# A change to a kernel

A Trainium2 kernel in raw Bass. Each change is traced through the code before it is run; then its result is given, and at the end why.

## The inputs

From the reference program:

~~~python
kernel_name = 'mk_decoder_postln_d1_seqx_r8_7f679b'
~~~

The reference program's inputs, by name, type and shape:

~~~text
x: float32 [16, 64, 256]
ctx_2048: float32 [16, 64, 256]
L0_attn_Wq: float32 [256, 256]
L0_attn_Wk: float32 [256, 256]
L0_attn_Wv: float32 [256, 256]
L0_attn_Wo: float32 [256, 256]
L0_xattn_Wq: float32 [64, 64]
L0_xattn_bq: float32 [64]
L0_xattn_Wk: float32 [64, 64]
L0_xattn_bk: float32 [64]
L0_xattn_Wv: float32 [64, 64]
L0_xattn_bv: float32 [64]
L0_xattn_Wo: float32 [64, 64]
L0_xattn_bo: float32 [64]
L0_ffn_rms_weight: float32 [256]
L0_ffn_router_w: float32 [256, 8]
L0_ffn_w_gate: float32 [8, 256, 128]
L0_ffn_w_up: float32 [8, 256, 128]
L0_ffn_w_down: float32 [8, 128, 256]
L0_ffn_sw_gate: float32 [256, 128]
L0_ffn_sw_up: float32 [256, 128]
L0_ffn_sw_down: float32 [128, 256]
~~~

## The kernel

This version passes the check below. Parts that the changes do not touch are left out, as marked.

~~~python
from contextlib import ExitStack
import numpy as np
import concourse.bass as bass
from concourse import mybir
F32 = mybir.dt.float32
F32R = mybir.dt.float32r
ALU = mybir.AluOpType
ACT = mybir.ActivationFunctionType
AX = mybir.AxisListType
P = 128
B, C, D = 16, 64, 256
NTOK = B * C
NPAIR = B // 2
H, HD = 16, 16
XH, XD = 8, 8
NE, F = 8, 128
LN_EPS, RMS_EPS = 1e-5, 1e-6
XROW = 32
MAXROW = 24
CREDIT = 32
def done(n):
    return n + 1 + CREDIT
def free(n, depth):
    return n + 1 + CREDIT - depth
# ... lines 25 to 52 left out
def build(nc, I, out):
    _, CAT, _ = constant_block()
    ncon = max(v[1] for v in CAT.values())
    ctx = ExitStack()
    with ctx:
        def sb(name, shape, dt=F32):
            return ctx.enter_context(nc.sbuf_tensor("b_" + name, shape, dt))
        def sem(name):
            return ctx.enter_context(nc.semaphore(name))
        bank = ctx.enter_context(nc.psum_tensor("bank", [P, 8, 512], F32))
        con = sb("con", [P, ncon])
        K = lambda k: con[:, CAT[k][0]:CAT[k][1]]
# ... lines 65 to 68 left out
        xw = sb("xw", [P, 5, P])
        xwo = sb("xwo", [P, 2, C])
        xb = sb("xb", [P, 5])
        bvb = sb("bvb", [P, 4 * C])
        rmsw = sb("rmsw", [P, D])
        rw = sb("rw", [P, 2, P])
        rw_r = sb("rw_r", [P, 2, 2, P], F32R)
# ... lines 76 to 85 left out
        roped = sb("roped", [P, 2, D])
        hilo = sb("hilo", [P, 2, 2, 2, D], F32R)
        cst = sb("cst", [P, D])
        vst = sb("vst", [P, 2, 2, 2, XH, XROW])
        nmax = sb("nmax", [P, 2, 2, 2, 4])
        mrow = sb("mrow", [4, 2, 2, D], F32R)
        ld_x, ld_w, ld_xn, ld_c, ld_f = sem("ld_x"), sem("ld_w"), sem("ld_xn"), sem("ld_c"), sem("ld_f")
        ld_ctx, ld_f2 = sem("ld_ctx"), sem("ld_f2")
        zeroed = sem("zeroed")
        vbd_zero = sem("vbd_zero")
        consts_ready = sem("consts_ready")
        p0_mm, p0_act, p0_dve = sem("p0_mm"), sem("p0_act"), sem("p0_dve")
        credit = {}
        def dsem(name):
            credit[name] = sem(name)
            return credit[name]
# ... lines 102 to 120 left out
        f_wtp, f_wT, f_wb = dsem("f_wtp"), dsem("f_wT"), dsem("f_wb")
        f_wrow = [sem("f_wrow0"), sem("f_wrow1")]
        f_whi, f_wlo, f_ahi, f_alo = dsem("f_whi"), dsem("f_wlo"), dsem("f_ahi"), dsem("f_alo")
        f_gu, f_silu, f_prod, f_act, f_dn = dsem("f_gu"), dsem("f_silu"), dsem("f_prod"), dsem("f_act"), dsem("f_dn")
        f_var, f_rstd, f_o, st_out = dsem("f_var"), dsem("f_rstd"), dsem("f_o"), sem("st_out")
        rw_ready = sem("rw_ready")
        credited = sem("credited")
        scopeA = ctx.enter_context(ExitStack())
        def sbA(name, shape, dt=F32):
            return scopeA.enter_context(nc.sbuf_tensor("a_" + name, shape, dt))
        QT = sbA("QT", [P, 2, NTOK])
        KT = sbA("KT", [P, 2, NTOK])
        V = sbA("V", [P, NPAIR, D])
        wo = sbA("wo", [P, 2, D])
        qst, kst = sbA("qst", [P, 2, 2, P]), sbA("kst", [P, 2, 2, P])
# ... lines 136 to 140 left out
        on = sbA("on", [P, 2, 2, 8, HD])
        ot = sbA("ot", [P, 2, 2, 2, C])
        scope0 = scopeA.enter_context(ExitStack())
        xT = scope0.enter_context(nc.sbuf_tensor("p_xT", [P, 2, NTOK], F32))
        wqkv = scope0.enter_context(nc.sbuf_tensor("p_wqkv", [P, 3, 2, D], F32))
        sel = scope0.enter_context(nc.sbuf_tensor("p_sel", [P, 16, P], F32))
        scope0.close()
        qm, km = sbA("qm", [P, 2, 2, 8, P]), sbA("km", [P, 2, 2, 8, P])
        scopeA.close()
        hT = sb("hT", [P, 2, 2, NTOK], F32R)
        wgu = sb("wgu", [P, NE + 1, 2, 2, F])
        wdn = sb("wdn", [P, NE + 1, D])
        scopeX = ctx.enter_context(ExitStack())
        def sbX(name, shape, dt=F32):
            return scopeX.enter_context(nc.sbuf_tensor("x_" + name, shape, dt))
# ... lines 156 to 165 left out
        def sbF(name, shape, dt=F32):
            return scopeF.enter_context(nc.sbuf_tensor("f_" + name, shape, dt))
        kflat = kmx[:].rearrange("p s h k -> p (s h k)")
        WE = 4 * F + D
# ... lines 170 to 192 left out
        class Chain:
            def __init__(self, eng, s):
                self.eng, self.s, self.base, self.k = eng, s, 0, 0
            def __call__(self, ins):
                self.k += 1
                ins.then_inc(self.s, 1)
                self.eng.wait_ge(self.s, self.base + self.k)
            def loop(self, it, first, per):
                self.start = self.base
                self.base = self.start + self.k_before + (it - first) * per
                self.k = 0
        def looped(eng, chain, lo, hi, body):
            start = chain.base + chain.k
            per = [0]
# ... lines 207 to 212 left out
        cur = {}
        def steps(eng, chain, step, unroll, first, lo, hi, last):
            for n in range(first, unroll * lo):
                step(n, n)
            start = chain.base + chain.k if chain else 0
            with eng.Fori(lo, hi) as j:
                cur["half"] = 2 * j
                if chain:
                    chain.base, chain.k = start + (j - lo) * step.links, 0
                for k in range(unroll):
                    step(unroll * j + k, k)
                if chain:
                    assert chain.k == step.links, chain.k
            if chain:
                chain.base, chain.k = start + (hi - lo) * step.links, 0
            for n in range(unroll * hi, last + 1):
                step(n, n)
        def valid(k, m, off, count=B):
            return (not isinstance(m, int)) or 0 <= m + off < count
        def all_steps(eng, chain, a_step, x_step, x_first, f_first):
            steps(eng, chain, a_step, 2, -2, 1, NPAIR // 2 - 1, NPAIR - 1)
            x_first()
            x_step(-4, -4)
            x_step(-3, -3)
            a_step(NPAIR, NPAIR)
            x_step(-2, -2)
            a_step(NPAIR + 1, NPAIR + 1)
            x_step(-1, -1)
            steps(eng, chain, x_step, 4, 0, 1, B // 4 - 1, B)
            f_first()
            for m in range(B + 1, B + 4):
                x_step(m, m)
        def pair_of(m, k, off):
            if isinstance(m, int):
                return (m + off) // 2
            return cur["half"] + (k + off) // 2
        def valid_pair(m, k, off):
            return (not isinstance(m, int)) or 0 <= m + off < B
        def wait_km_staged(eng, m, k):
            if not isinstance(m, int) or m >= 0:
                for hp in range(2):
                    wait_km(eng, m, k, hp)
        def wait_mrow_free(eng, m, k, gr):
            s = ((k - 2) % 4) * 2 + gr
            if isinstance(m, int):
                if m >= 2:
                    eng.wait_ge(x_mrow[s], 16 * ((m - 2) // 4 + 1))
            else:
                eng.wait_ge(x_mrow[s], (m - k) * 4 + 16 * ((k - 2) // 4 + 1))
        def evac_phase0(eng, copy, s, parity):
            for n in range(parity, 12, 2):
                eng.wait_ge(p0_mm, n + 1)
                if n < 8:
                    w, gr, hf = n // 4, (n // 2) % 2, n % 2
                    ins = copy((QT, KT)[w][:, gr, 512 * hf:512 * hf + 512], bank[:, n, :])
                else:
                    v = n - 8
                    ins = copy(V[:, 2 * v:2 * v + 2, :].rearrange("p a d -> p (a d)"), bank[:, n % 8, :])
                ins.then_inc(s, 1)
        def expert(ei):
            return NE if ei == 0 else ei - 1
        def order(i):
            return expert(i // 2), i % 2
        NI = 2 * (NE + 1)
        GU = (3, 5)
        ACC = (0, 1, 2, 7)
        def pair_floor(m, k):
            return m // 2 if isinstance(m, int) else cur["half"] + k // 2
        def pair_floor2(m, k):
            return (m + 2) // 2 if isinstance(m, int) else cur["half"] + (k + 2) // 2
        def wait_km(eng, m, k, hp):
            if isinstance(m, int):
                eng.wait_ge(x_km[k % 4][hp], 32 * (m // 4 + 1))
            else:
                eng.wait_ge(x_km[k % 4][hp], (m - k) * 8 + 32 * (k // 4 + 1))
        def wait_mrow(eng, m, k, gr):
            s = (k % 4) * 2 + gr
            if isinstance(m, int):
                eng.wait_ge(x_mrow[s], 16 * (m // 4 + 1))
            else:
                eng.wait_ge(x_mrow[s], (m - k) * 4 + 16 * (k // 4 + 1))
        def s2_tile(m, k, t):
            return (m, k, t - 2) if t >= 2 else (m - 1, k - 1, t + 6)
        block = ctx.enter_context(nc.Block())
        @block.sync
        def _(sp):
            sp.dma_start(xT[:, :, 0:512], I["xT"].rearrange("(c p) t -> p c t", p=P)[:, :, 0:512]).then_inc(ld_x, 16)
            sp.dma_start(wqkv[:], I["wqkv"]).then_inc(ld_w, 16)
            sp.dma_start(xT[:, :, 512:1024], I["xT"].rearrange("(c p) t -> p c t", p=P)[:, :, 512:1024]).then_inc(ld_x, 16)
            sp.dma_start(con[:, :], I["con"]).then_inc(ld_c, 16)
            sp.dma_start(sel[:].rearrange("p a b -> p (a b)"), I["sel"]).then_inc(ld_c, 16)
            sp.dma_start(wo[:], I["wo"]).then_inc(ld_xn, 16)
            sp.dma_start(x_sb[:], I["x"].rearrange("(n p) d -> p n d", p=P)).then_inc(ld_xn, 16)
            sp.dma_start(cx[:], I["ctx"].rearrange("(n p) d -> p n d", p=P)).then_inc(ld_ctx, 16)
            for o, name in ((xw, "xw"), (xwo, "xwo"), (xb, "xb")):
                sp.dma_start(o[:], I[name]).then_inc(ld_ctx, 16)
            sp.dma_start(bvb[:], I["xbv"].rearrange("(o n) -> o n", o=1).to_broadcast((P, 4 * C))).then_inc(ld_ctx, 16)
            sp.dma_start(rmsw[:], I["rms"].rearrange("(o n) -> o n", o=1).to_broadcast((P, D))).then_inc(ld_f, 16)
            sp.dma_start(rw[:], I["rw"]).then_inc(ld_f, 16)
            def x_step(m, k):
                if valid(k, m, 0):
                    sp.wait_ge(x_mte, done(2 * m + 1))
                    dst = qx[MAXROW:MAXROW + 3 * XROW + 1:XROW, k % 4, 1, :].bitcast(F32)
                    sp.dma_start(dst, mrow[:, k % 2, 1, :].bitcast(F32)).then_inc(x_mrow[(k % 4) * 2 + 1], 16)
                if valid(k, m, 2):
                    sp.wait_ge(x_stack[1], done(m + 2))
                    sp.wait_ge(x_s2, free(8 * (m + 2) + 7, 32))
                    for j in range(4):
                        r = slice(XROW * j, XROW * j + XROW)
                        sp.dma_start(kmx[r, (k + 2) % 4, j::4, :].bitcast(F32),
                                     kstage[r, k % 2, :, :].bitcast(F32)).then_inc(x_km[(k + 2) % 4][j // 2], 16)
                if valid(k, m, 1):
                    sp.wait_ge(x_mte, done(2 * (m + 1)))
                    dst = qx[MAXROW:MAXROW + 3 * XROW + 1:XROW, (k + 1) % 4, 0, :].bitcast(F32)
                    sp.dma_start(dst, mrow[:, (k + 1) % 2, 0, :].bitcast(F32)).then_inc(x_mrow[((k + 1) % 4) * 2], 16)
            def a_step(n, k):
                if n == NPAIR + 1:
                    sp.wait_ge(a_x1, done(NPAIR - 1))
                    for o, name in ((wgu, "wgu"), (wdn, "wdn")):
                        sp.dma_start(o[:], I[name]).then_inc(ld_f2, 16)
            for n in (-3, -2):
                x_step(n, n)
            a_step(NPAIR + 1, NPAIR + 1)
            x_step(-1, -1)
            steps(sp, None, x_step, 4, 0, 1, B // 4 - 1, B)
            sp.wait_ge(f_wT, done(0))
            for e in range(NE):
                sp.wait_ge(f_wb, free(e, 2))
                sp.dma_start(wrow[:, e % 2, :], wT[e:e + 1, :]).then_inc(f_wrow[e % 2], 16)
            for t in range(NPAIR):
                sp.wait_ge(f_o, done(t))
                sp.dma_start(out.rearrange("(n p) d -> p n d", p=P)[:, t, :], fy[:, t, :]).then_inc(st_out, 16)
            sp.wait_ge(st_out, 16 * NPAIR)
        @block.gpsimd
        def _(pool):
# ... lines 348 to 355 left out
            g.memset(half[:, 3:4], 1.0 / D)
            g.memset(kmx[:].bitcast(F32), 0.0).then_inc(zeroed, 1)
            link(g.memset(vst[:], 0.0))
            g.memset(vst[:, :, :, :, :, XD:XD + 1], 1.0).then_inc(zeroed, 1)
            pool.wait_ge(ld_c, 32)
            pool.wait_ge(consts_ready, 1)
            pool.wait_ge(p0_act, 6)
            pool.wait_ge(p0_dve, 6)
            def rstd_of(v, eps_col, o, w):
                link(g.tensor_tensor(o, v, half[:, eps_col:eps_col + 1].to_broadcast((P, w)), ALU.add))
                return g.tensor_tensor(o, o, half[:, 0:1].to_broadcast((P, w)), ALU.pow)
            def a_step(n, k):
                if valid(k, n, 1, NPAIR):
                    u = (k + 1) % 2
                    pool.wait_ge(a_s2, free(n + 1, 2))
                    for gr in range(2):
                        g.tensor_tensor(qm[:, u, gr],
                                        QT[:, gr, bass.ds((n + 1) * P, P)].rearrange("p (o t) -> p o t", o=1).to_broadcast((P, 8, P)),
                                        K("headmask").rearrange("p (h o) -> p h o", o=1).to_broadcast((P, 8, P)),
                                        ALU.mult).then_inc(a_qm, 1)
                if valid(k, n, -2, NPAIR):
                    u = k % 2
                    pool.wait_ge(a_var, done(n - 2))
                    rstd_of(mv[:, u, 1:2], 1, rstd[:, u:u + 1], 1).then_inc(a_rstd, 1)
                if valid(k, n, 2, NPAIR):
                    u = k % 2
                    pool.wait_ge(a_s1, free(n + 2, 2))
                    g.tensor_tensor(km[:, u, 1],
                                    KT[:, 1, bass.ds((n + 2) * P, P)].rearrange("p (o t) -> p o t", o=1).to_broadcast((P, 8, P)),
                                    K("headmask").rearrange("p (h o) -> p h o", o=1).to_broadcast((P, 8, P)),
                                    ALU.mult).then_inc(a_km[1], 1)
            a_step.links = 2
            def x_step(m, k):
                if k % 2 and valid_pair(m, k, 3):
                    n = pair_of(m, k, 3)
                    for w in range(2):
                        pool.wait_ge(x_ropes, done(2 * n + w))
                        pool.wait_ge(x_lo, free(2 * n + w, 2))
                        g.tensor_tensor(roped[:, w], rope[:, w, 0], rope[:, w, 1], ALU.add).then_inc(x_roped, 1)
                    for w in range(2):
                        pool.wait_ge(x_hi, done(2 * n + w))
                        g.tensor_tensor(hilo[:, ((k + 3) // 2) % 2, w, 1], roped[:, w], hilo[:, ((k + 3) // 2) % 2, w, 0].bitcast(F32),
                                        ALU.subtract).then_inc(x_lo, 1)
                if k % 2 == 0 and valid_pair(m, k, -4):
                    n = pair_of(m, k, -4)
                    pool.wait_ge(x_var, done(n))
                    rstd_of(mv[:, 0, 1:2], 1, rstd[:, 0:1], 1).then_inc(x_rstd, 1)
                if k % 2 == 0 and valid_pair(m, k, -4):
                    n, u = pair_of(m, k, -4), ((k - 4) // 2) % 2
                    pool.wait_ge(x_sq, done(n))
                    link(g.tensor_tensor(ms[:, u:u + 1], ms[:, u:u + 1], half[:, 3:4], ALU.mult))
                    rstd_of(ms[:, u:u + 1], 2, rr[:, u:u + 1], 1).then_inc(x_rr, 1)
            x_step.links = 2 + 4
            def split_weights(ei):
                pool.wait_ge(f_whi, done(ei))
                e = expert(ei)
                g.tensor_tensor(w_r[:, ei % 2, 1, 0:4 * F], wgu[:, e].rearrange("p u c f -> p (u c f)"),
                                w_r[:, ei % 2, 0, 0:4 * F].bitcast(F32), ALU.subtract)
                g.tensor_tensor(w_r[:, ei % 2, 1, 4 * F:WE], wdn[:, e], w_r[:, ei % 2, 0, 4 * F:WE].bitcast(F32),
                                ALU.subtract).then_inc(f_wlo, 1)
            all_steps(pool, link, a_step, x_step, lambda: None, lambda: split_weights(0))
            for ei in range(1, NE + 1):
                e = expert(ei)
                split_weights(ei)
                pool.wait_ge(f_wrow[e % 2], 16 * (e // 2 + 1))
                pool.wait_ge(f_act, free(2 * e + 3, 4))
                g.partition_broadcast(wb[:, e % 2, :], wrow[0:1, e % 2, :]).then_inc(f_wb, 1)
            for hf in range(2):
                pool.wait_ge(f_var, done(4 * hf + 3))
                t = slice(4 * hf, 4 * hf + 4)
                rstd_of(fmv[:, t, 1], 1, frstd[:, t], 4).then_inc(f_rstd, 1)
        @block.scalar
        def _(sc):
            a = nc.scalar
            link = Chain(sc, act_link)
            evac_phase0(sc, lambda o, i: a.copy(o, i), p0_act, 0)
            sc.wait_ge(p0_dve, 6)
            sc.wait_ge(p0_act, 6)
            sc.wait_ge(vbd_zero, 1)
            sc.wait_ge(credited, 1)
            def a_step(n, k):
                if valid(k, n, 0, NPAIR):
                    u = k % 2
                    sc.wait_ge(a_pv, free(n, 2))
                    for b in range(2):
                        t = slice(64 * b, 64 * b + 64)
                        last = a.copy(vbd[t, u, :, b, 0:HD], V[t, bass.ds(n, 1), :].rearrange("p o (h d) -> p (o h) d", h=H))
                    last.then_inc(a_vbd, 1)
                    sc.wait_ge(a_s2, done(n))
                    a.activation(pt[:, u].rearrange("p h q -> p (h q)"), bank[:, 2:4, :].rearrange("p a b -> p (a b)"),
                                 ACT.Exp, scale=float(HD) ** -0.5).then_inc(a_pt, 1)
                if valid(k, n, 2, NPAIR):
                    u, tok = k % 2, bass.ds((n + 2) * P, P)
                    sc.wait_ge(a_s2, free(n + 2, 2))
                    a.copy(qst[:, u], QT[:, :, tok]).then_inc(a_st, 1)
                    a.copy(kst[:, u], KT[:, :, tok]).then_inc(a_st, 1)
                if valid(k, n, -1, NPAIR):
                    u = (k - 1) % 2
                    sc.wait_ge(a_t, done(n - 1))
                    sc.wait_ge(a_y, free(n - 1, 2))
                    a.copy(ot[:, u].rearrange("p h b q -> p b h q"),
                           bank[:, 5, 0:256].rearrange("p (b h q) -> p b h q", b=2, h=2)).then_inc(a_ot, 1)
            def evac_m(m, k, gr):
                sc.wait_ge(x_mt, done(2 * m + gr))
                wait_mrow_free(sc, m, k, gr)
                a.copy(mrow[:, k % 2, gr, :], bank[0:4, 2, 0:256]).then_inc(x_mte, 1)
            def x_step(m, k):
                for t in range(8):
                    mb, kb, tb = s2_tile(m, k, t)
                    if valid(kb, mb, 0):
                        i = 8 * mb + tb
                        sc.wait_ge(x_s2, done(i))
                        if tb % 4 == 0:
                            sc.wait_ge(x_pv, free(2 * mb + tb // 4, 2))
                        a.activation(px[:, tb // 4, tb % 4].rearrange("p c q -> p (c q)"), bank[:, 5 + t % 2, :], ACT.Exp,
                                     scale=float(XD) ** -0.5).then_inc(x_exp, 1)
                    if t == 1 and valid(k, m, 0):
                        evac_m(m, k, 1)
                    if t == 2 and valid(k, m, 2):
                        sc.wait_ge(x_spread[1], done(m + 2))
                        wait_km_staged(sc, m, k)
                        a.activation(kstage[:, k % 2], bank[:, 1, :].rearrange("p (g q) -> p g q", g=2),
                                     ACT.Identity, bias=K("onescol")).then_inc(x_stack[1], 1)
                    if t == 3 and valid(k, m, 2):
                        sc.wait_ge(x_spread[0], done(m + 2))
                        sc.wait_ge(x_s2, free(8 * (m + 2) + 7, 32))
                        a.copy(qx[:, (k + 2) % 4], bank[:, 0, :].rearrange("p (g q) -> p g q", g=2)).then_inc(x_stack[0], 1)
                    if t == 0 and k % 2 and valid(k, m, 1):
                        n = pair_of(m, k, 1)
                        sc.wait_ge(x_v, free(n, 1))
                        a.copy(cst[:], cx[:, bass.ds(n, 1), :].rearrange("p o d -> p (o d)")).then_inc(x_cst, 1)
                    if t == 7 and k % 2 and valid_pair(m, k, 3):
                        n = pair_of(m, k, 3)
                        for w in range(2):
                            sc.wait_ge(x_roped, done(2 * n + w))
                            sc.wait_ge(x_spread[w], free(2 * n + 1, 4))
                            a.copy(hilo[:, ((k + 3) // 2) % 2, w, 0], roped[:, w]).then_inc(x_hi, 1)
                    if t == 5 and valid(k, m, 1):
                        evac_m(m + 1, k + 1, 0)
                    if t == 5 and k % 2 == 0 and valid_pair(m, k, -4):
                        n, u = pair_of(m, k, -4), ((k - 4) // 2) % 2
                        sc.wait_ge(x_x2, done(n))
                        if not (isinstance(n, int) and n == 0):
                            sc.wait_ge(x_sq, free(n, 1))
                        sc.wait_ge(x_rr, free(n, 2))
                        a.activation(sq[:], x_sb[:, bass.ds(n, 1), :].rearrange("p o d -> p (o d)"), ACT.Square,
                                     accum_out=ms[:, u:u + 1]).then_inc(x_sq, 1)
                    if t == 6 and k % 2 and valid_pair(m, k, -5):
                        n = pair_of(m, k, -5)
                        sc.wait_ge(x_ht, done(n))
                        a.copy(hT[:, 0, :, bass.ds(n * P, P)], bank[:, 0, 0:D].rearrange("p (c t) -> p c t", c=2)).then_inc(x_hhi, 1)
            def split_weights(ei):
                e = expert(ei)
                sc.wait_ge(f_dn, free(2 * ei + 1, 4))
                a.copy(w_r[:, ei % 2, 0, 0:4 * F], wgu[:, e].rearrange("p u c f -> p (u c f)"))
                a.copy(w_r[:, ei % 2, 0, 4 * F:WE], wdn[:, e]).then_inc(f_whi, 1)
            def x_first():
                sc.wait_ge(ld_ctx, 16 * 5)
            def f_first():
                sc.wait_ge(x_s2, done(8 * B - 1))
                sc.wait_ge(ld_f2, 32)
                split_weights(0)
            all_steps(sc, None, a_step, x_step, x_first, f_first)
            for hf in range(2):
                sc.wait_ge(f_lt, done(hf))
                a.copy(lT[:, 512 * hf:512 * hf + 512], bank[0:NE, 5 + hf, :]).then_inc(f_lte, 1)
            split_weights(1)
            sc.wait_ge(f_lsub, done(0))
            a.activation(ex[:], lg[:], ACT.Exp).then_inc(f_exp, 1)
            for i in range(NI):
# ... lines 526 to 528 left out
                if i == 1:
                    sc.wait_ge(f_wtp, done(0))
                    a.copy(wT[:], bank[0:NE, 1:3, :].rearrange("p a b -> p (a b)")).then_inc(f_wT, 1)
                sc.wait_ge(f_act, done(i))
                sc.wait_ge(f_dn, free(i, 2))
                a.copy(act_r[:, i % 2, 0], act[:, i % 2]).then_inc(f_ahi, 1)
                if i % 2 == 0 and 2 <= i and i // 2 + 1 <= NE:
                    split_weights(i // 2 + 1)
        @block.vector
        def _(ve):
            v = nc.vector
            link = Chain(ve, dve_link)
            link(v.memset(vbd[:], 0.0))
            v.memset(vbd[0:64, :, :, 0, HD:HD + 1], 1.0)
            v.memset(vbd[64:128, :, :, 1, HD:HD + 1], 1.0).then_inc(vbd_zero, 1)
            evac_phase0(ve, lambda o, i: v.tensor_copy(o, i), p0_dve, 1)
            ve.wait_ge(ld_c, 32)
            v.tensor_copy(sel_r[:], sel[:])
            v.tensor_copy(sameb_r[:], K("sameb")).then_inc(consts_ready, 1)
            ve.wait_ge(ld_ctx, 16 * 5)
            ve.wait_ge(ld_f, 32)
            link(v.tensor_copy(rw_r[:, 0], rw[:]))
            v.tensor_tensor(rw_r[:, 1], rw[:], rw_r[:, 0].bitcast(F32), ALU.subtract).then_inc(rw_ready, 1)
            for n in (1, 3):
                link(v.tensor_tensor(xw[:, n], xw[:, n], K("signrow"), ALU.mult))
                link(v.tensor_tensor(xb[:, n:n + 1], xb[:, n:n + 1], K("signcol"), ALU.mult))
            ve.wait_ge(p0_act, 6)
            ve.wait_ge(p0_dve, 6)
            ve.wait_ge(credited, 1)
            ve.wait_ge(ld_xn, 32)
            def statistics(src, u, sem_var, bn_n):
                v.bn_stats(stats[:, u], src).then_inc(bn_done, 1)
                ve.wait_ge(bn_done, done(bn_n))
                v.memset(wait_here[:], 0.0)
                v.bn_aggr(mv[:, u], stats[:, u]).then_inc(sem_var, 1)
            def normalised(o, src, u, sem_rstd, n):
                ve.wait_ge(sem_rstd, done(n))
                return v.tensor_scalar(o, src, mv[:, u, 0:1], rstd[:, u:u + 1], ALU.subtract, ALU.mult)
            def a_step(n, k):
                if valid(k, n, -1, NPAIR):
                    u = (k - 1) % 2
                    ve.wait_ge(a_pv, done(n - 1))
                    o = bank[:, 4, 0:8 * 2 * (HD + 1)].rearrange("p (h b d) -> p h b d", h=8, b=2)
                    link(v.reciprocal(rsum[:, u], o[:, :, :, HD]))
                    ve.wait_ge(a_t, free(n - 1, 2))
                    for b in range(2):
                        last = v.tensor_tensor(on[:, u, b], o[:, :, b, 0:HD],
                                               rsum[:, u, :, b:b + 1].to_broadcast((P, 8, HD)), ALU.mult)
                    last.then_inc(a_on, 1)
                if valid(k, n, 2, NPAIR):
                    u = k % 2
                    ve.wait_ge(a_s1, free(n + 2, 2))
                    v.tensor_tensor(km[:, u, 0],
                                    KT[:, 0, bass.ds((n + 2) * P, P)].rearrange("p (o t) -> p o t", o=1).to_broadcast((P, 8, P)),
                                    K("headmask").rearrange("p (h o) -> p h o", o=1).to_broadcast((P, 8, P)),
                                    ALU.mult).then_inc(a_km[0], 1)
                if valid(k, n, -2, NPAIR):
                    u = k % 2
                    ve.wait_ge(a_y, done(n - 2))
                    v.tensor_tensor(ysum[:, u], bank[:, 6 + u, 0:D], x_sb[:, bass.ds(n - 2, 1), :].rearrange("p o d -> p (o d)"),
                                    ALU.add).then_inc(a_sum, 1)
                    ve.wait_ge(a_sum, done(n - 2))
                    statistics(ysum[:, u], u, a_var, n - 2)
                if valid(k, n, 1, NPAIR):
                    u = (k + 1) % 2
                    ve.wait_ge(a_s1, done(n + 1))
                    v.tensor_reduce(negmax[:, u], bank[:, 0:2, :].rearrange("p a (h k) -> p (a h) k", k=C), AX.X, ALU.max,
                                    negate=True).then_inc(a_max, 1)
                    ve.wait_ge(a_max, done(n + 1))
                    ve.wait_ge(a_s2, free(n + 1, 2))
                    v.tensor_tensor(shift[:, u], K("fold").rearrange("p (o q) -> p o q", o=1).to_broadcast((P, H, C)),
                                    negmax[:, u].rearrange("p (h o) -> p h o", o=1).to_broadcast((P, H, C)),
                                    ALU.mult).then_inc(a_shift, 1)
                if valid(k, n, -2, NPAIR):
                    u = k % 2
                    normalised(x_sb[:, bass.ds(n - 2, 1), :].rearrange("p o d -> p (o d)"), ysum[:, u], u, a_rstd,
                               n - 2).then_inc(a_x1, 1)
            a_step.links = 2
            def x_step(m, k):
                for t in range(8):
                    if valid(k, m, 1):
                        ve.wait_ge(x_s1, done(8 * (m + 1) + t))
                        if t % 4 == 0:
                            ve.wait_ge(x_mt, free(2 * (m + 1) + t // 4, 4))
                        v.tensor_reduce(nmax[:, (k + 1) % 2, t // 4, (t // 2) % 2, 2 * (t % 2):2 * (t % 2) + 2],
                                        bank[:, 3 + t % 2, :].rearrange("p (h k) -> p h k", h=2), AX.X, ALU.max,
                                        negate=True).then_inc(x_max, 1)
                    s = (k - 1) % 2
                    if t == 5 and valid(k, m, -1):
                        ve.wait_ge(x_pv, done(2 * (m - 1) + 1))
                        v.transpose(tn[:, s].rearrange("p a b -> p (a b)"), bank[:, 7, :]).then_inc(x_n1, 1)
                    if t == 6 and valid(k, m, -1):
                        ve.wait_ge(x_n1, done(m - 1))
                        link(v.reciprocal(rs[:, s], tn[:, s, :, XD]))
                        v.tensor_tensor(tn[:, s, :, 0:XD], tn[:, s, :, 0:XD],
                                        rs[:, s].rearrange("p (a o) -> p a o", o=1).to_broadcast((P, 16, XD)), ALU.mult).then_inc(x_n2, 1)
                    if t == 7 and valid(k, m, -1):
                        ve.wait_ge(x_n2, done(m - 1))
                        v.transpose(onx[:, (k - 1) % 4].rearrange("p g q -> p (g q)"),
                                    tn[:, s].rearrange("p a b -> p (a b)")).then_inc(x_norm, 1)
                    if (t == 7 and k % 2 == 0 and valid_pair(m, k, 4)) or (t == 0 and k % 2 and valid_pair(m, k, 3)):
                        n = pair_of(m, k, 4 if t == 7 else 3)
                        for w in (0 if t == 7 else 1,):
                            ve.wait_ge((x_pq, x_pk)[w], done(2 * n + 1))
                            ve.wait_ge(x_roped, free(2 * n + w, 2))
                            for r in range(2):
                                last = v.scalar_tensor_tensor(rope[:, w, r], bank[:, w, 256 * r:256 * r + 256],
                                                              xb[:, 2 * w + r:2 * w + r + 1], K(("cos", "sin")[r]), ALU.add, ALU.mult)
                            last.then_inc(x_ropes, 1)
                    if t == 7 and k % 2 and valid(k, m, 1):
                        n = pair_of(m, k, 1)
                        ve.wait_ge(x_v, done(n))
                        ve.wait_ge(x_pv, free(4 * n + 3, 8))
                        v.tensor_tensor(vst[:, ((k + 1) // 2) % 2].rearrange("p c b h r -> p (c b h) r")[:, :, 0:XD],
                                        bank[:, 2, 0:D].rearrange("p (n d) -> p n d", d=XD),
                                        bvb[:].rearrange("p (n d) -> p n d", d=XD), ALU.add).then_inc(x_vst, 1)
                    if t == 0 and k % 2 == 0 and valid_pair(m, k, -4):
                        n = pair_of(m, k, -4)
                        ve.wait_ge(x_y, done(n))
                        xs = x_sb[:, bass.ds(n, 1), :].rearrange("p o d -> p (o d)")
                        v.scalar_tensor_tensor(ysum[:, 0], bank[:, 1, 0:D], xb[:, 4:5], xs, ALU.add, ALU.add).then_inc(x_ysum, 1)
                        ve.wait_ge(x_ysum, done(n))
                        statistics(ysum[:, 0], 0, x_var, NPAIR + n)
                    if t == 7 and k % 2 and valid_pair(m, k, -5):
                        n = pair_of(m, k, -5)
                        ve.wait_ge(x_hhi, done(n))
                        tok = bass.ds(n * P, P)
                        v.tensor_tensor(hT[:, 1, :, tok], bank[:, 0, 0:D].rearrange("p (c t) -> p c t", c=2),
                                        hT[:, 0, :, tok].bitcast(F32), ALU.subtract).then_inc(x_hlo, 1)
                    if t == 2 and k % 2 and valid_pair(m, k, -5):
                        n, u = pair_of(m, k, -5), ((k - 5) // 2) % 2
                        ve.wait_ge(x_rr, done(n))
                        ve.wait_ge(x_ht, free(n, 2))
                        v.scalar_tensor_tensor(hx[:, u], x_sb[:, bass.ds(n, 1), :].rearrange("p o d -> p (o d)"), rr[:, u:u + 1],
                                               rmsw[:], ALU.mult, ALU.mult).then_inc(x_h, 1)
                    if t == 3 and k % 2 == 0 and valid_pair(m, k, -4):
                        n = pair_of(m, k, -4)
                        normalised(x_sb[:, bass.ds(n, 1), :].rearrange("p o d -> p (o d)"), ysum[:, 0], 0, x_rstd, n).then_inc(x_x2, 1)
            x_step.links = 4
            def x_first():
                ve.wait_ge(zeroed, 2)
                ve.wait_ge(ld_f, 32)
            all_steps(ve, link, a_step, x_step, x_first, lambda: None)
            ve.wait_ge(f_lg, done(0))
            lps = bank[:, 0, 0:NPAIR * NE].rearrange("p (t e) -> p t e", e=NE)
            link(v.tensor_reduce(lmax[:], lps, AX.X, ALU.max))
            link(v.tensor_tensor(lg[:], lps, lmax[:].rearrange("p (t o) -> p t o", o=1).to_broadcast((P, NPAIR, NE)), ALU.subtract))
            self_l = [lg[:, t].rearrange("p (i o) -> p i o", o=1).to_broadcast((P, NE, NE)) for t in range(NPAIR)]
            other_l = [lg[:, t].rearrange("p (o j) -> p o j", o=1).to_broadcast((P, NE, NE)) for t in range(NPAIR)]
# ... lines 678 to 690 left out
            v.tensor_tensor(wsel[:], wsel[:], lmax[:].rearrange("p (t o) -> p t o", o=1).to_broadcast((P, NPAIR, NE)),
                            ALU.mult).then_inc(f_w, 1)
            for i in range(NI):
                e, hf = order(i)
# ... lines 695 to 702 left out
                else:
                    ve.wait_ge(f_wb, done(e))
                    v.tensor_tensor(act[:, i % 2], pr[:, i % 2], wb[:, e % 2, 512 * hf:512 * hf + 512], ALU.mult).then_inc(f_act, 1)
                ve.wait_ge(f_ahi, done(i))
                v.tensor_tensor(act_r[:, i % 2, 1], act[:, i % 2], act_r[:, i % 2, 0].bitcast(F32), ALU.subtract).then_inc(f_alo, 1)
            for hf in range(2):
                ve.wait_ge(f_dn, done(2 * NE + hf))
# ... lines 710 to 713 left out
                ve.wait_ge(f_rstd, done(hf))
                for t in range(4 * hf, 4 * hf + 4):
                    v.tensor_scalar(fy[:, t], fy[:, t], fmv[:, t, 0:1], frstd[:, t:t + 1], ALU.subtract, ALU.mult).then_inc(f_o, 1)
        @block.tensor
        def _(pe):
            mm = nc.tensor.matmul
            pe.wait_ge(ld_w, 16)
            pe.wait_ge(ld_x, 32)
            for n in range(12):
                if n >= 8:
                    pe.wait_ge((p0_act, p0_dve)[n % 2], (n - 8) // 2 + 1)
                for part in range(1 if n < 8 else 2):
                    for c in range(2):
                        if n < 8:
                            w, gr, hf = n // 4, (n // 2) % 2, n % 2
                            last = mm(bank[:, n, :], wqkv[:, w, c, P * gr:P * gr + P], xT[:, c, 512 * hf:512 * hf + 512],
                                      start=c == 0, stop=c == 1)
                        else:
                            t = 2 * (n - 8) + part
                            last = mm(bank[:, n % 8, D * part:D * part + D], xT[:, c, P * t:P * t + P], wqkv[:, 2, c, :],
                                      start=c == 0, stop=c == 1)
                last.then_inc(p0_mm, 1)
            pe.wait_ge(p0_act, 6)
            pe.wait_ge(p0_dve, 6)
            pe.wait_ge(consts_ready, 1)
            pe.wait_ge(credited, 1)
            pe.wait_ge(ld_xn, 32)
            def a_step(n, k):
                u = k % 2
                if valid(k, n, -1, NPAIR):
                    w = (k - 1) % 2
                    pe.wait_ge(a_pt, done(n - 1))
                    pe.wait_ge(a_vbd, done(n - 1))
                    pe.wait_ge(a_on, free(n - 1, 1))
                    for h in range(H):
                        o = 34 * (h // 2)
                        last = mm(bank[64 * (h % 2):64 * (h % 2) + 64, 4, o:o + 34], pt[:, w, h, :],
                                  vbd[:, w, h].rearrange("p b d -> p (b d)"), start=True, stop=True, skip_group_check=True)
                    last.then_inc(a_pv, 1)
                if valid(k, n, 1, NPAIR):
                    w = (k + 1) % 2
                    pe.wait_ge(a_st, done(2 * n + 3))
                    pe.wait_ge(a_max, free(n + 1, 1))
                    for gr in range(2):
                        pe.wait_ge(a_km[gr], done(n + 1))
                        for b in range(2):
                            t = slice(64 * b, 64 * b + 64)
                            last = mm(bank[t, gr, :], qst[:, w, gr, t], km[:, w, gr, :, t], start=True, stop=True)
                    last.then_inc(a_s1, 1)
                if valid(k, n, -2, NPAIR):
                    pe.wait_ge(a_ot, done(n - 2))
                    pe.wait_ge(a_sum, free(n - 2, 2))
                    for h2 in range(2):
                        last = mm(bank[:, 6 + u, 0:D], ot[:, u, h2].rearrange("p b q -> p (b q)"), wo[:, h2, :], start=h2 == 0, stop=h2 == 1)
                    last.then_inc(a_y, 1)
                if valid(k, n, 0, NPAIR):
                    pe.wait_ge(a_shift, done(n))
                    pe.wait_ge(a_qm, done(2 * n + 1))
                    pe.wait_ge(a_pt, free(n, 1))
                    for gr in range(2):
                        mm(bank[:, 2 + gr, :], sameb_r[:], shift[:, u, 8 * gr:8 * gr + 8, :], start=True, stop=False, skip_group_check=True)
                        for b in range(2):
                            t = slice(64 * b, 64 * b + 64)
                            last = mm(bank[t, 2 + gr, :], kst[:, u, gr, t], qm[:, u, gr, :, t], start=False, stop=True,
                                      skip_group_check=True)
                    last.then_inc(a_s2, 1)
                if valid(k, n, -1, NPAIR):
                    w = (k - 1) % 2
                    pe.wait_ge(a_on, done(n - 1))
                    pe.wait_ge(a_ot, free(n - 1, 1))
                    for b in range(2):
                        last = nc.tensor.transpose(bank[:, 5, P * b:P * b + P], on[:, w, b].rearrange("p h d -> p (h d)"), K("ident"))
                    last.then_inc(a_t, 1)
# ... lines 787 to 907 left out
                        for wp, hp in ((0, 0), (0, 1), (1, 0)):
                            last = mm(bank[:, GU[i % 2] + u, :], w_r[:, (i // 2) % 2, wp, (2 * u + c) * F:(2 * u + c) * F + F],
                                      hT[:, hp, c, t], start=n == 0, stop=n == 5)
                            n += 1
                last.then_inc(f_gu, 1)
            def x_first():
                pe.wait_ge(ld_ctx, 16 * 5)
                pe.wait_ge(zeroed, 2)
                pe.wait_ge(a_shift, done(NPAIR - 1))
                pe.wait_ge(a_pt, done(NPAIR - 1))
            def f_first():
                pe.wait_ge(x_hlo, done(3))
                gate_up(0)
            all_steps(pe, None, a_step, x_step, x_first, f_first)
            pe.wait_ge(x_hlo, done(NPAIR - 1))
            pe.wait_ge(rw_ready, 1)
            for hf in range(2):
                n = 0
# ... lines 926 to 954 left out
def kernel(**inp):
    import concourse.bacc as bacc
    from concourse.bass_utils import run_bass_kernel_spmd
    def arr(a):
        return np.ascontiguousarray(np.asarray(a))
# ... lines 960 to 964 left out
    def twice(w):
        z = np.zeros((P, P), w.dtype)
        z[:C, :C] = z[C:, C:] = w
        return z
# ... lines 969 to 979 left out
    A = {
# ... lines 981 to 985 left out
        "xb": np.stack([np.tile(w, 2) for w in (bq, bq[partner], bk, bk[partner], bo)], axis=1),
        "xbv": np.tile(a["L0_xattn_bv"], 4), "rms": a["L0_ffn_rms_weight"],
# ... lines 988 to 994 left out
    for name, v in A.items():
        v = np.ascontiguousarray(v)
        arrays["in_" + name] = v
        aps[name] = nc.dram_tensor("in_" + name, v.shape, mybir.dt.from_np(v.dtype), kind="ExternalInput").ap()
    out = nc.dram_tensor("out_y", (NTOK, D), F32, kind="ExternalOutput").ap()
# ... lines 1000 to 1003 left out
~~~

## The check

Each version is built for the chip and then run in the instruction-level simulator with its race detector on. The run must end, and the outputs must be finite and agree with the reference within bounds. A version can fail by a data race, a semaphore race, a deadlock, NaN or inf, wrong values, a read of memory that it has not written, or a refusal by the build. The simulator fills memory that was never written with NaN and refuses most reads of bytes that still belong to an earlier tile.

## Change 1, to the kernel above

~~~diff
--- before.py
+++ after.py
@@ -124,6 +124,7 @@
         f_gu, f_silu, f_prod, f_act, f_dn = dsem("f_gu"), dsem("f_silu"), dsem("f_prod"), dsem("f_act"), dsem("f_dn")
         f_var, f_rstd, f_o, st_out = dsem("f_var"), dsem("f_rstd"), dsem("f_o"), sem("st_out")
         rw_ready = sem("rw_ready")
+        x_consts = sem("x_consts")
         credited = sem("credited")
         scopeA = ctx.enter_context(ExitStack())
         def sbA(name, shape, dt=F32):
@@ -145,7 +146,8 @@
         wqkv = scope0.enter_context(nc.sbuf_tensor("p_wqkv", [P, 3, 2, D], F32))
         sel = scope0.enter_context(nc.sbuf_tensor("p_sel", [P, 16, P], F32))
         scope0.close()
-        qm, km = sbA("qm", [P, 2, 2, 8, P]), sbA("km", [P, 2, 2, 8, P])
+        masked = sbA("masked", [P, 2, 2, 2, 8, P])
+        qm, km = [masked[:, 1 - u, 0] for u in range(2)], [masked[:, 1 - u, 1] for u in range(2)]
         scopeA.close()
         hT = sb("hT", [P, 2, 2, NTOK], F32R)
         wgu = sb("wgu", [P, NE + 1, 2, 2, F])
@@ -230,7 +232,7 @@
         def valid(k, m, off, count=B):
             return (not isinstance(m, int)) or 0 <= m + off < count
         def all_steps(eng, chain, a_step, x_step, x_first, f_first):
-            steps(eng, chain, a_step, 2, -2, 1, NPAIR // 2 - 1, NPAIR - 1)
+            steps(eng, chain, a_step, 2, -1, 1, NPAIR // 2 - 1, NPAIR - 1)
             x_first()
             x_step(-4, -4)
             x_step(-3, -3)
@@ -259,8 +261,8 @@
                     eng.wait_ge(x_mrow[s], 16 * ((m - 2) // 4 + 1))
             else:
                 eng.wait_ge(x_mrow[s], (m - k) * 4 + 16 * ((k - 2) // 4 + 1))
-        def evac_phase0(eng, copy, s, parity):
-            for n in range(parity, 12, 2):
+        def evac_phase0(eng, copy, s, first, end):
+            for n in range(first, end, 2):
                 eng.wait_ge(p0_mm, n + 1)
                 if n < 8:
                     w, gr, hf = n // 4, (n // 2) % 2, n % 2
@@ -296,9 +298,10 @@
         block = ctx.enter_context(nc.Block())
         @block.sync
         def _(sp):
+            sp.dma_start(wqkv[:, 0], I["wqkv"][:, 0]).then_inc(ld_w, 16)
             sp.dma_start(xT[:, :, 0:512], I["xT"].rearrange("(c p) t -> p c t", p=P)[:, :, 0:512]).then_inc(ld_x, 16)
-            sp.dma_start(wqkv[:], I["wqkv"]).then_inc(ld_w, 16)
             sp.dma_start(xT[:, :, 512:1024], I["xT"].rearrange("(c p) t -> p c t", p=P)[:, :, 512:1024]).then_inc(ld_x, 16)
+            sp.dma_start(wqkv[:, 1:3], I["wqkv"][:, 1:3]).then_inc(ld_w, 16)
             sp.dma_start(con[:, :], I["con"]).then_inc(ld_c, 16)
             sp.dma_start(sel[:].rearrange("p a b -> p (a b)"), I["sel"]).then_inc(ld_c, 16)
             sp.dma_start(wo[:], I["wo"]).then_inc(ld_xn, 16)
@@ -359,8 +362,8 @@
             g.memset(vst[:, :, :, :, :, XD:XD + 1], 1.0).then_inc(zeroed, 1)
             pool.wait_ge(ld_c, 32)
             pool.wait_ge(consts_ready, 1)
-            pool.wait_ge(p0_act, 6)
-            pool.wait_ge(p0_dve, 6)
+            pool.wait_ge(p0_act, 4)
+            pool.wait_ge(p0_dve, 4)
             def rstd_of(v, eps_col, o, w):
                 link(g.tensor_tensor(o, v, half[:, eps_col:eps_col + 1].to_broadcast((P, w)), ALU.add))
                 return g.tensor_tensor(o, o, half[:, 0:1].to_broadcast((P, w)), ALU.pow)
@@ -369,7 +372,7 @@
                     u = (k + 1) % 2
                     pool.wait_ge(a_s2, free(n + 1, 2))
                     for gr in range(2):
-                        g.tensor_tensor(qm[:, u, gr],
+                        g.tensor_tensor(qm[u][:, gr],
                                         QT[:, gr, bass.ds((n + 1) * P, P)].rearrange("p (o t) -> p o t", o=1).to_broadcast((P, 8, P)),
                                         K("headmask").rearrange("p (h o) -> p h o", o=1).to_broadcast((P, 8, P)),
                                         ALU.mult).then_inc(a_qm, 1)
@@ -380,7 +383,9 @@
                 if valid(k, n, 2, NPAIR):
                     u = k % 2
                     pool.wait_ge(a_s1, free(n + 2, 2))
-                    g.tensor_tensor(km[:, u, 1],
+                    if isinstance(n, int) and n == -1:
+                        pool.wait_ge(p0_mm, 12)
+                    g.tensor_tensor(km[u][:, 1],
                                     KT[:, 1, bass.ds((n + 2) * P, P)].rearrange("p (o t) -> p o t", o=1).to_broadcast((P, 8, P)),
                                     K("headmask").rearrange("p (h o) -> p h o", o=1).to_broadcast((P, 8, P)),
                                     ALU.mult).then_inc(a_km[1], 1)
@@ -413,6 +418,7 @@
                                 w_r[:, ei % 2, 0, 0:4 * F].bitcast(F32), ALU.subtract)
                 g.tensor_tensor(w_r[:, ei % 2, 1, 4 * F:WE], wdn[:, e], w_r[:, ei % 2, 0, 4 * F:WE].bitcast(F32),
                                 ALU.subtract).then_inc(f_wlo, 1)
+            a_step(-2, -2)
             all_steps(pool, link, a_step, x_step, lambda: None, lambda: split_weights(0))
             for ei in range(1, NE + 1):
                 e = expert(ei)
@@ -428,11 +434,6 @@
         def _(sc):
             a = nc.scalar
             link = Chain(sc, act_link)
-            evac_phase0(sc, lambda o, i: a.copy(o, i), p0_act, 0)
-            sc.wait_ge(p0_dve, 6)
-            sc.wait_ge(p0_act, 6)
-            sc.wait_ge(vbd_zero, 1)
-            sc.wait_ge(credited, 1)
             def a_step(n, k):
                 if valid(k, n, 0, NPAIR):
                     u = k % 2
@@ -455,6 +456,15 @@
                     sc.wait_ge(a_y, free(n - 1, 2))
                     a.copy(ot[:, u].rearrange("p h b q -> p b h q"),
                            bank[:, 5, 0:256].rearrange("p (b h q) -> p b h q", b=2, h=2)).then_inc(a_ot, 1)
+            evac_phase0(sc, lambda o, i: a.copy(o, i), p0_act, 0, 8)
+            sc.wait_ge(p0_dve, 4)
+            sc.wait_ge(p0_act, 4)
+            sc.wait_ge(vbd_zero, 1)
+            sc.wait_ge(credited, 1)
+            a_step(-2, -2)
+            evac_phase0(sc, lambda o, i: a.copy(o, i), p0_act, 8, 12)
+            sc.wait_ge(p0_dve, 6)
+            sc.wait_ge(p0_act, 6)
             def evac_m(m, k, gr):
                 sc.wait_ge(x_mt, done(2 * m + gr))
                 wait_mrow_free(sc, m, k, gr)
@@ -541,21 +551,9 @@
             link(v.memset(vbd[:], 0.0))
             v.memset(vbd[0:64, :, :, 0, HD:HD + 1], 1.0)
             v.memset(vbd[64:128, :, :, 1, HD:HD + 1], 1.0).then_inc(vbd_zero, 1)
-            evac_phase0(ve, lambda o, i: v.tensor_copy(o, i), p0_dve, 1)
             ve.wait_ge(ld_c, 32)
             v.tensor_copy(sel_r[:], sel[:])
             v.tensor_copy(sameb_r[:], K("sameb")).then_inc(consts_ready, 1)
-            ve.wait_ge(ld_ctx, 16 * 5)
-            ve.wait_ge(ld_f, 32)
-            link(v.tensor_copy(rw_r[:, 0], rw[:]))
-            v.tensor_tensor(rw_r[:, 1], rw[:], rw_r[:, 0].bitcast(F32), ALU.subtract).then_inc(rw_ready, 1)
-            for n in (1, 3):
-                link(v.tensor_tensor(xw[:, n], xw[:, n], K("signrow"), ALU.mult))
-                link(v.tensor_tensor(xb[:, n:n + 1], xb[:, n:n + 1], K("signcol"), ALU.mult))
-            ve.wait_ge(p0_act, 6)
-            ve.wait_ge(p0_dve, 6)
-            ve.wait_ge(credited, 1)
-            ve.wait_ge(ld_xn, 32)
             def statistics(src, u, sem_var, bn_n):
                 v.bn_stats(stats[:, u], src).then_inc(bn_done, 1)
                 ve.wait_ge(bn_done, done(bn_n))
@@ -578,7 +576,7 @@
                 if valid(k, n, 2, NPAIR):
                     u = k % 2
                     ve.wait_ge(a_s1, free(n + 2, 2))
-                    v.tensor_tensor(km[:, u, 0],
+                    v.tensor_tensor(km[u][:, 0],
                                     KT[:, 0, bass.ds((n + 2) * P, P)].rearrange("p (o t) -> p o t", o=1).to_broadcast((P, 8, P)),
                                     K("headmask").rearrange("p (h o) -> p h o", o=1).to_broadcast((P, 8, P)),
                                     ALU.mult).then_inc(a_km[0], 1)
@@ -604,6 +602,13 @@
                     normalised(x_sb[:, bass.ds(n - 2, 1), :].rearrange("p o d -> p (o d)"), ysum[:, u], u, a_rstd,
                                n - 2).then_inc(a_x1, 1)
             a_step.links = 2
+            evac_phase0(ve, lambda o, i: v.tensor_copy(o, i), p0_dve, 1, 8)
+            ve.wait_ge(p0_act, 4)
+            ve.wait_ge(p0_dve, 4)
+            ve.wait_ge(credited, 1)
+            a_step(-2, -2)
+            evac_phase0(ve, lambda o, i: v.tensor_copy(o, i), p0_dve, 9, 12)
+            ve.wait_ge(ld_xn, 32)
             def x_step(m, k):
                 for t in range(8):
                     if valid(k, m, 1):
@@ -667,7 +672,14 @@
             x_step.links = 4
             def x_first():
                 ve.wait_ge(zeroed, 2)
+                ve.wait_ge(ld_ctx, 16 * 5)
                 ve.wait_ge(ld_f, 32)
+                link(v.tensor_copy(rw_r[:, 0], rw[:]))
+                v.tensor_tensor(rw_r[:, 1], rw[:], rw_r[:, 0].bitcast(F32), ALU.subtract).then_inc(rw_ready, 1)
+                for n in (1, 3):
+                    link(v.tensor_tensor(xw[:, n], xw[:, n], K("signrow"), ALU.mult))
+                    link(v.tensor_tensor(xb[:, n:n + 1], xb[:, n:n + 1], K("signcol"), ALU.mult))
+                ve.sem_inc(x_consts, 1)
             all_steps(ve, link, a_step, x_step, x_first, lambda: None)
             ve.wait_ge(f_lg, done(0))
             lps = bank[:, 0, 0:NPAIR * NE].rearrange("p (t e) -> p t e", e=NE)
@@ -717,9 +729,9 @@
         @block.tensor
         def _(pe):
             mm = nc.tensor.matmul
-            pe.wait_ge(ld_w, 16)
-            pe.wait_ge(ld_x, 32)
             for n in range(12):
+                pe.wait_ge(ld_w, 16 * (1 + (n >= 4)))
+                pe.wait_ge(ld_x, 16 * (1 + (n % 2 or n >= 8)))
                 if n >= 8:
                     pe.wait_ge((p0_act, p0_dve)[n % 2], (n - 8) // 2 + 1)
                 for part in range(1 if n < 8 else 2):
@@ -733,8 +745,6 @@
                             last = mm(bank[:, n % 8, D * part:D * part + D], xT[:, c, P * t:P * t + P], wqkv[:, 2, c, :],
                                       start=c == 0, stop=c == 1)
                 last.then_inc(p0_mm, 1)
-            pe.wait_ge(p0_act, 6)
-            pe.wait_ge(p0_dve, 6)
             pe.wait_ge(consts_ready, 1)
             pe.wait_ge(credited, 1)
             pe.wait_ge(ld_xn, 32)
@@ -750,6 +760,9 @@
                         last = mm(bank[64 * (h % 2):64 * (h % 2) + 64, 4, o:o + 34], pt[:, w, h, :],
                                   vbd[:, w, h].rearrange("p b d -> p (b d)"), start=True, stop=True, skip_group_check=True)
                     last.then_inc(a_pv, 1)
+                if isinstance(n, int) and n == 0:
+                    pe.wait_ge(p0_act, 6)
+                    pe.wait_ge(p0_dve, 6)
                 if valid(k, n, 1, NPAIR):
                     w = (k + 1) % 2
                     pe.wait_ge(a_st, done(2 * n + 3))
@@ -758,7 +771,7 @@
                         pe.wait_ge(a_km[gr], done(n + 1))
                         for b in range(2):
                             t = slice(64 * b, 64 * b + 64)
-                            last = mm(bank[t, gr, :], qst[:, w, gr, t], km[:, w, gr, :, t], start=True, stop=True)
+                            last = mm(bank[t, gr, :], qst[:, w, gr, t], km[w][:, gr, :, t], start=True, stop=True)
                     last.then_inc(a_s1, 1)
                 if valid(k, n, -2, NPAIR):
                     pe.wait_ge(a_ot, done(n - 2))
@@ -774,7 +787,7 @@
                         mm(bank[:, 2 + gr, :], sameb_r[:], shift[:, u, 8 * gr:8 * gr + 8, :], start=True, stop=False, skip_group_check=True)
                         for b in range(2):
                             t = slice(64 * b, 64 * b + 64)
-                            last = mm(bank[t, 2 + gr, :], kst[:, u, gr, t], qm[:, u, gr, :, t], start=False, stop=True,
+                            last = mm(bank[t, 2 + gr, :], kst[:, u, gr, t], qm[u][:, gr, :, t], start=False, stop=True,
                                       skip_group_check=True)
                     last.then_inc(a_s2, 1)
                 if valid(k, n, -1, NPAIR):
@@ -911,7 +924,7 @@
                             n += 1
                 last.then_inc(f_gu, 1)
             def x_first():
-                pe.wait_ge(ld_ctx, 16 * 5)
+                pe.wait_ge(x_consts, 1)
                 pe.wait_ge(zeroed, 2)
                 pe.wait_ge(a_shift, done(NPAIR - 1))
                 pe.wait_ge(a_pt, done(NPAIR - 1))
~~~

### Trace

1. Hunks, in order.
- New semaphore `x_consts`.
- `qm`/`km` become views of one `masked` tile, half `1 - u`, laid over the phase-0 tiles.
- `all_steps` starts `a_step` at -1.
- `evac_phase0` takes `first, end`.
- SP: `wqkv` is split into `[:, 0]` and `[:, 1:3]`, both on `ld_w`, with the order changed around the two `xT` halves on `ld_x`.
- Pool: p0 waits drop from 6 to 4, `a_step(-2, -2)` is explicit, and a `p0_mm` 12 wait is added at n = -1.
- Scalar: evacuation 0..8, then `a_step(-2)`, then 8..12.
- Vector: constants come before the evacuation; 1..8, `a_step(-2)`, 9..12; the `rw_r`, `xw`, `xb` work moves to `x_first`, which signals `x_consts`.
- Tensor: `ld_w` and `ld_x` are waited per n, the p0 waits of 6 move to n == 0 in `a_step`, and `x_first` waits `x_consts`.

2. Overlay of `masked`. Bytes per partition: `xT` is 2*1024*4 = 8 KiB, `wqkv` 3*2*256*4 = 6 KiB, `sel` 16*128*4 = 8 KiB, so offsets are 0-8, 8-14 and 14-22 KiB. `masked` is 2*2*2*8*128*4 = 32 KiB, equal to the old `qm` plus `km`. Index `1 - u` puts `qm[1]` at 0-8, `km[1]` at 8-16, `qm[0]` at 16-24 and `km[0]` at 24-32. Step -2 has n+2 = 0, u = 0, so it writes only `km[0]`, beyond all three phase-0 tiles. That early write is safe from phase 0.

3. Step -1 on pool writes `qm[0]`, over `sel`. The last printed reader of `sel` is `v.tensor_copy(sel_r[:], sel[:])`, followed on the same queue by the copy carrying `consts_ready`; pool waits `consts_ready` and `ld_c` 32. The vector queue is strict FIFO, and the increment belongs to the later instruction. Pool then writes `km[1]` over `wqkv` after `pool.wait_ge(p0_mm, 12)`. The vector engine's `km[1][:, 0]` comes after its evacuation of n = 11, which waits `p0_mm` 12. `qm[1]`, over `xT`, is written at n = 0, after pool's same wait. These close.

4. Views: `qm[u][:, gr]` is [128, 8, 128] and `km[w][:, gr, :, t]` is [128, 8, 64], the same shapes as before. Dim 0 remains the partition. Space is unchanged.

5. Do the first loads still reach TensorE in order? SP issues
`sp.dma_start(wqkv[:, 0], ...).then_inc(ld_w, 16)` and, two transfers later, `sp.dma_start(wqkv[:, 1:3], ...).then_inc(ld_w, 16)`, with no wait between. TensorE does `pe.wait_ge(ld_w, 16 * (1 + (n >= 4)))`: 16 for n = 0..3, and 32 from n = 4. Both transfers can be in flight while the wait for 16 stands. Each increments in up to 16 separate parts as its engines finish, so 10 from the first and 6 from the second also satisfy 16 while part of `wqkv[:, 0]` is missing. The Trainium skill (DMA page) states that two DMAs in flight on one semaphore let the wait pass before the earlier has landed, and that sharing the SP queue gives no completion order.

6. The same question for `ld_x`: the two `xT` halves each add 16, and `pe.wait_ge(ld_x, 16 * (1 + (n % 2 or n >= 8)))` gives 16 for n = 0, 2, 4, 6 and 32 for odd n and n >= 8. At n = 0 the matmul reads `xT[:, c, 0:512]`, while the count 16 may include increments of the other half. The old lines waited 32 on `ld_x` and 16 on a `ld_w` with only one transfer, so neither wait was ambiguous. Both new partial waits can be met by different increments. This is a semaphore race at the first matmul.

7. Other shared DMA semaphores: `ld_c` waits 32 of 32, `ld_xn` 32 of 32, `ld_ctx` 80 of 80, `ld_f` 32 of 32, `ld_f2` 32 of 32. All are totals. Only the two semaphores in the changed TensorE waits are partial.

8. Phase-0 banks. For n = 8..11 the V products go to banks 0..3. For n = 8, `p0_act` >= 1 means bank 0's first contents were copied; for n = 11, `p0_dve` >= 2 covers bank 3. These waits hold. The V contents are then read by scalar (n = 8, 10) and vector (n = 9, 11), taking each counter to 5 and then 6.

9. What holds the next writer of banks 0 and 1? TensorE's first step is n = -1: `valid(k, n, 1)` is true with n+1 = 0, and `mm(bank[t, gr, :], ...)` writes banks 0 and 1. Its waits: `a_st` done(1), set by scalar in `a_step(-2)`, before `evac_phase0(..., 8, 12)`; `a_km[0]` done(0), from vector's `a_step(-2)`, before its evacuation of 9; `a_km[1]` done(0), from pool, which needs p0 counters of 4 only; `a_max` free(0, 1) = 32, met by the credit. The waits for 6 stand under `n == 0`, one step later. Therefore nothing printed orders these writes after the V copies out of banks 0 and 1. That is a second fault, a PSUM data race. At n = 0 the waits for 6 do cover banks 2 and 3 before s2.

10. Moved constants: `rw_r`, `xw` and `xb` are now written in vector's `x_first`, after `ld_ctx` 80 and `ld_f` 32. The sign multiplications are each linked, so their completion is waited before `ve.sem_inc(x_consts, 1)`; TensorE waits `x_consts`, and `rw_ready` is still waited before the router. The sequencer-side increment is sound here because of those link waits. The links fall between the loops, and `steps` takes `start = chain.base + chain.k`, so the chain counts follow.

11. Steps: every engine that does work at -2 calls it explicitly (pool: km; scalar: qst and kst; vector: km). TensorE at -2 has no valid branch, and SP does not use the a loop. No wait lost its producer. The order of `credited` sits partly in lines left out; every early step that uses credit on scalar and vector waits it, while pool's own wait is not visible.

12. Weighing. Two faults stand: the partial waits on `ld_w` and `ld_x`, met at the first matmul, and the unguarded overwrite of banks 0 and 1 at step -1. The semaphore fault comes first and exists on every schedule, because both transfers are issued with no order between their increments. The forecast is a semaphore race, with the bank data race as the alternative should the two SP transfers be taken as ordered.

Verdict before the run: it fails with a semaphore race (chance of passing: 4 in 100).

### Result

The version failed with a semaphore race.

~~~text
SemaphoreRace: PE (I-2882) waits for semaphore $101 ld_w >= 16, which can be met by SP (I-52) (incremented it to 16) and also by SP (I-55) (incremented it to 32): on hardware the wait may pass after either.
~~~

## Trying a fix

Step 5 found it: PE (I-2882) waits `ld_w` >= 16, which SP (I-52) and SP (I-55) both feed. Step 6's `ld_x` and step 9's banks 0 and 1 are mended too. Each of these loads, waited for separately, gets its own semaphore; ordering the loads would serialise them.

~~~diff
--- before.py
+++ after.py
@@ -126,4 +126,5 @@
         rw_ready = sem("rw_ready")
         x_consts = sem("x_consts")
+        ld_x2, ld_w2 = sem("ld_x2"), sem("ld_w2")
         credited = sem("credited")
         scopeA = ctx.enter_context(ExitStack())
@@ -301,6 +302,6 @@
             sp.dma_start(wqkv[:, 0], I["wqkv"][:, 0]).then_inc(ld_w, 16)
             sp.dma_start(xT[:, :, 0:512], I["xT"].rearrange("(c p) t -> p c t", p=P)[:, :, 0:512]).then_inc(ld_x, 16)
-            sp.dma_start(xT[:, :, 512:1024], I["xT"].rearrange("(c p) t -> p c t", p=P)[:, :, 512:1024]).then_inc(ld_x, 16)
-            sp.dma_start(wqkv[:, 1:3], I["wqkv"][:, 1:3]).then_inc(ld_w, 16)
+            sp.dma_start(xT[:, :, 512:1024], I["xT"].rearrange("(c p) t -> p c t", p=P)[:, :, 512:1024]).then_inc(ld_x2, 16)
+            sp.dma_start(wqkv[:, 1:3], I["wqkv"][:, 1:3]).then_inc(ld_w2, 16)
             sp.dma_start(con[:, :], I["con"]).then_inc(ld_c, 16)
             sp.dma_start(sel[:].rearrange("p a b -> p (a b)"), I["sel"]).then_inc(ld_c, 16)
@@ -731,6 +732,6 @@
             mm = nc.tensor.matmul
             for n in range(12):
-                pe.wait_ge(ld_w, 16 * (1 + (n >= 4)))
-                pe.wait_ge(ld_x, 16 * (1 + (n % 2 or n >= 8)))
+                pe.wait_ge(ld_w2 if n >= 4 else ld_w, 16)
+                pe.wait_ge(ld_x2 if n % 2 or n >= 8 else ld_x, 16)
                 if n >= 8:
                     pe.wait_ge((p0_act, p0_dve)[n % 2], (n - 8) // 2 + 1)
@@ -761,5 +762,5 @@
                                   vbd[:, w, h].rearrange("p b d -> p (b d)"), start=True, stop=True, skip_group_check=True)
                     last.then_inc(a_pv, 1)
-                if isinstance(n, int) and n == 0:
+                if isinstance(n, int) and n == -1:
                     pe.wait_ge(p0_act, 6)
                     pe.wait_ge(p0_dve, 6)
~~~

Each load semaphore now has one producer, so 16 means that its data landed; `ld_x` and `ld_w` are waited at n = 0, before the later pair. The waits for 6 precede the first write of banks 0 and 1, and both evacuations finish without needing `a_s1`, so no cycle arises. Two more semaphores must fit, and a left-out user of the old counts would break; both risks look small. Chance of passing: 88 in 100.

The patched version passed the check.

The run confirms that the four edits together pass, in simulation only, as no chip ran the patched version; the bank edit was not tested alone. The patch cures the fault and keeps the early start. The forecast's "Each load semaphore now has one producer" is false: `ld_c`, `ld_xn`, `ld_ctx` and `ld_f` still have several, waited as totals. "The first write of banks 0 and 1" holds only for writes after phase 0, whose own matmuls write both banks earlier. At n = -1, counts of 5 would suffice for banks 0 and 1; 6 gives up overlap with the bank 2 and 3 copies, which must be done before `a_step` at n = 0 writes those banks.

## Why change 1 failed

The deciding rule is on the Trainium skill's DMA page: increments of two DMAs in flight on one semaphore can together meet a wait meant for the first.

Before the change, `ld_w` had one transfer, and both `ld_x` transfers were waited as 32.

A chip would be harmed too: each transfer raises the count in parts, so a matmul could read part of `wqkv` before it arrives.

The trace in hindsight. Step 5 decided it, and step 6 rightly found the twin on `ld_x`.

Step 5's "two transfers later" is false: two transfers stand between, so the second `ld_w` transfer is the third after the first.

Step 7's "Only the two semaphores in the changed TensorE waits are partial" is false: `f_wrow`, `x_mrow` and `x_km` are also waited below their final totals. For `f_wrow`, `sp.wait_ge(f_wb, free(e, 2))` orders the repeats.

Step 9's bank race was never reported by a run, since the semaphore race came first. The printed waits support it, and the patched version closes it.

Step 11's remark on pool's `credited` wait rested on left-out lines. The failing run settles the `ld_w` doubt only.

To carry over. When one load is split into several DMAs so that work can start early, check that every wait below the semaphore's total can be met only by the transfers it stands for; unordered DMAs that are waited for separately need a semaphore each, even on one queue.
